# A change to a kernel

A Trainium2 kernel in raw Bass. Each change is traced through the code before it is run; then its result is given, and at the end why.

## The inputs

From the reference program:

~~~python
kernel_name = 'mk_decoder_postln_d1_seqx_r8_cb0b83'
~~~

The reference program's inputs, by name, type and shape:

~~~text
x: float32 [4, 256, 256]
ctx_1024: float32 [4, 256, 128]
L0_attn_Wq: float32 [2048, 256]
L0_attn_Wk: float32 [2048, 256]
L0_attn_Wv: float32 [2048, 256]
L0_attn_Wa: float32 [2048, 256]
L0_attn_ba: float32 [2048]
L0_attn_Wb: float32 [16, 256]
L0_attn_bb: float32 [16]
L0_attn_Wg: float32 [2048, 256]
L0_attn_Wo: float32 [256, 2048]
L0_attn_qc_w: float32 [2048, 1, 4]
L0_attn_qc_b: float32 [2048]
L0_attn_kc_w: float32 [2048, 1, 4]
L0_attn_kc_b: float32 [2048]
L0_attn_vc_w: float32 [2048, 1, 4]
L0_attn_vc_b: float32 [2048]
L0_attn_ln_g: float32 [128]
L0_attn_ln_b: float32 [128]
L0_xattn_in_proj_w: float32 [256, 128]
L0_xattn_conv_w: float32 [256, 1, 4]
L0_xattn_conv_b: float32 [256]
L0_xattn_x_proj_w: float32 [40, 256]
L0_xattn_dt_proj_w: float32 [256, 8]
L0_xattn_dt_proj_b: float32 [256]
L0_xattn_A_log: float32 [256, 16]
L0_xattn_D: float32 [256]
L0_ffn_w1: float32 [1024, 256]
L0_ffn_w2: float32 [1024, 256]
L0_ffn_w3: float32 [256, 1024]
~~~

## The kernel

This version passes the check below. Parts that the changes do not touch are left out, as marked.

~~~python
from contextlib import ExitStack
import numpy as np
import concourse.bass as bass
from concourse import mybir
ALU = mybir.AluOpType
ACT = mybir.ActivationFunctionType
F32 = mybir.dt.float32
BF16 = mybir.dt.bfloat16
AX = mybir.AxisListType.X
P = 128
B, S, HID = 4, 256, 256
T = B * S
H, D = 16, 128
SCALE = D ** -0.5
HG = 4
G = H // HG
NB = HG * B
KT = HID // P
TAPS = 4
EPS = 1e-5
N8 = S // 8
NV = 3 * TAPS + 4
def flat(ap):
    return ap.rearrange("p s b -> p (s b)") if len(ap.shape) == 3 else ap.rearrange("p k s b -> p k (s b)")
def lowbit(n):
    return n & -n
RING = 6
def plan_attention():
# ... lines 29 to 31 left out
        mid = 8 * (n + 1)
# ... lines 33 to 36 left out
        mid = 8 * (n + 1)
# ... lines 38 to 57 left out
STEPS, GRAMS, MERGES, AHEAD, WITHIN = plan_attention()
STEP = {s: i for i, s in enumerate(STEPS)}
GRAM = {g: i for i, g in enumerate(GRAMS)}
MERGE = {a: j for j, a in enumerate(MERGES)}
def merge_step(j):
    mid, q = MERGES[j]
    return STEP[(mid, lowbit(mid), q)]
def gram_taker(g):
    return "vec" if g[0] == "block" else "act"
def taken_by(i):
    e = gram_taker(GRAMS[i])
    return e, sum(gram_taker(g) == e for g in GRAMS[:i + 1])
def masked_by_pool(j):
    return lowbit(MERGES[j][0]) <= 16
def pool_masks(j):
    return sum(masked_by_pool(i) for i in range(j + 1))
RESCALE = []
# ... lines 75 to 80 left out
Y_ORDER = [(half, b) for half in range(S // P) for b in range(B)]
RESCALED = {mid: i + 1 for i, mid in enumerate(RESCALE)}
def free(ap, offset, dims):
    return bass.AP(ap.tensor, ap.offset + offset, [ap.ap[0]] + dims)
def pairs(t, hl):
    return t[:, :, hl * B:hl * B + B].rearrange("p s b -> p b s")
def columns(block, m, q):
    return block.rearrange("p s b -> p (s b)")[:, q::m // 8]
def attention(nc, ctx, d, sb, sem, bank, c):
    xT = sb("xT", [P, KT, T])
    wall = sb("wall", [P, HG, 4, KT, D])
    wbT = sb("wbT", [P, KT, H])
    vec = sb("vec", [P, HG, NV])
    bb = sb("bb", [P, H])
    wo = sb("wo", [P, HG, HID])
    lnv = sb("lnv", [P, 2])
    K = sb("K", [P, S, NB])
    KQ = sb("KQ", [P, 2, S, NB])
    W = sb("W", [P, S, NB])
    A = sb("A", [P, S, NB])
    RP = sb("RP", [P, 2, S, NB])
    V = sb("V", [P, NB * S + 64])
    V4 = sb("V4", [P, 8, NB])
    E = sb("E", [P, 2, 2, 4, 4 * NB])
    C5 = sb("C5", [P, 2, 2, 5 * NB])
    GH = sb("GH", [P, 2, 2, 4, 4, NB])
# ... lines 107 to 112 left out
    VT = sb("VT", [P, 2, P])
    tot = {m: sb(f"tot{m}", [P, S // m, NB]) for m in (4, 8, 16, 32, 64, 128)}
    tot[2] = RP[:, 0, 0:S // 2, :]
    yacc, cst = c.x1, c.cst
    Vr = V[:, 0:NB * S].rearrange("p (s b) -> p s b", b=NB)
    Kf, Of = (t.rearrange("p s b -> p (s b)") for t in (K[:, :, :], RP[:, 1]))
    RAW = B * (S + TAPS - 1)
    raw = [V[:, i * RAW:(i + 1) * RAW].rearrange("p (b s) -> p b s", b=B) for i in range(2)]
    sq = [RP[:, 0].rearrange("p s b -> p (s b)")[:, i * 512:(i + 1) * 512] for i in range(2)]
    sd = V
    BD, GM, TR, RR = bank[0:2], bank[2:4], bank[4:6], bank[6:8]
    PJ = [GM[0], GM[1], TR[0], TR[1]]
    bands = c.ps[:, 0:2 * 512].rearrange("p (x k u f) -> p x k u f", x=2, k=2, u=4)
    bandps = [t[:, :].rearrange("p (k u f) -> p k u f", k=2, u=4) for t in BD]
    s_in = sem("inputs_loaded")
    s_wts = sem("weights_loaded")
    s_arr = sem("engines_arrived")
    s_go = sem("next_group")
    names = ["proj_done", "proj_taken", "conv_done", "silu_done", "decay_ready", "beta_ready",
             "kq_ready", "w_ready", "pads_zero", "gram_done", "gram_vec", "gram_act", "gram_pool", "band_done",
             "gh_ready", "decays_ready", "v4_ready", "v_ready", "turn_done", "turned",
             "merge_done", "merged", "rescaled", "o_ready", "mean_done", "centred", "squared",
             "var_done", "ln_ready", "std_ready", "scaled", "affine_done", "norm_ready", "gate_done", "gate_ready", "y_done", "y_added",
             "dve_step", "pool_step", "affine_ready", "wts_used"]
    q = {n: sem(n) for n in names}
    s_x1 = sem("x1_step")
    s_x1s = sem("x1_std")
    s_const = sem("constants_set")
    c.s_x1, c.s_go = s_x1, s_go
    all_group_sems = [q[n] for n in names]
    NA = 2 * HG * 2
    def item_of(j):
        if j < NA:
            return j // 4, 3 + (j // 2) % 2, j % 2
        j -= NA
        return j // 6, 2 - (j // 2) % 3, j % 2
    NJ = 5 * HG * 2
    def sync_prog(sp):
        sp.dma_start(xT[:, :, :], d["xT"].rearrange("(k p) t -> p k t", p=P)).then_inc(s_in, 16)
        sp.dma_start(wbT[:, :, :], d["wbT"].rearrange("(k p) h -> p k h", p=P)).then_inc(s_in, 16)
        sp.dma_start(bb[:, :], d["bb"].partition_broadcast(P)).then_inc(s_in, 16)
        sp.dma_start(lnv[:, :], d["lnv"]).then_inc(s_in, 16)
        sp.dma_start(cst[:, :], d["cst"]).then_inc(s_in, 16)
        with sp.Fori(0, G) as g:
            sp.dma_start(vec[:, :, :], d["vec"][g]).then_inc(s_wts, 16)
            for hl in range(HG):
                sp.dma_start(wall[:, hl], d["wall"][g, hl]).then_inc(s_wts, 16)
            sp.dma_start(wo[:, :, :], d["wo"][g]).then_inc(s_wts, 16)
            sp.wait_ge(q["proj_done"], NJ)
            sp.dma_start(wall[:, :, 0], d["wg"][g]).then_inc(s_wts, 16)
            sp.wait_ge(s_arr, 4)
            for s_ in all_group_sems + [s_wts, s_arr]:
                sp.sem_clear(s_)
            sp.sem_inc(s_go, 1)
    def group_end(eng, g):
        eng.drain().then_inc(s_arr, 1)
        eng.wait_ge(s_go, g + 1)
    def pe_prog(pe):
        ident = cst[:, 0:P]
        ones = c.ones
        pe.wait_ge(s_in, 16 * 5)
        pe.wait_ge(s_const, 2)
        with pe.Fori(0, G) as g:
            pe.wait_ge(s_wts, 16 * (HG + 2))
            for j in range(NJ):
                hl, mat, half = item_of(j)
                if j >= 4:
                    pe.wait_ge(q["proj_taken"], j - 3)
                for kt in range(KT):
                    if mat < 4:
                        lhs = wall[:, hl, mat, kt, :]
                    else:
                        lhs = c.wbg[:, hl, kt:kt + 1].broadcast_to([P, P])
                    if mat == 4 and kt == 0 and j == item0_beta:
                        pe.wait_ge(q["wts_used"], 1)
                    mm = pe.matmul(PJ[j % 4][:, :], lhs, xT[:, kt, 512 * half:512 * half + 512],
                                   start=(kt == 0), stop=(kt == KT - 1))
                mm.then_inc(q["proj_done"], 1)
            pe.wait_ge(q["proj_taken"], NJ)
            pe.wait_ge(q["kq_ready"], HG)
            pe.wait_ge(q["silu_done"], 3 * HG)
            def gram(i):
                kind, at = GRAMS[i]
                if i >= 2:
                    e, k = taken_by(i - 2)
                    pe.wait_ge(q["gram_" + e], k)
                mid, qi = (8 * at, 0) if kind == "block" else MERGES[at]
                m = 8 if kind == "block" else lowbit(mid)
                tau = mid if kind == "block" else mid - m
                kk = columns(K[:, tau:tau + m, :], m, qi)
                qq = KQ[:, :, mid:mid + m, qi::m // 8]
                out = GM[i % 2][:, 0:256].rearrange("p (k t b) -> p k t b", k=2, t=m)
                pe.matmul(out, kk, qq, start=True, stop=True).then_inc(q["gram_done"], 1)
            def band(n):
                pe.wait_ge(q["gram_vec"], n + 1)
                if n:
                    pe.wait_ge(q["gh_ready"], n)
                for x in range(2):
                    for u in range(4):
                        mm = pe.matmul(bandps[x][:, :, u, NB * u:],
                                       cst[:, SEL + 4 * x + u:SEL + 4 * x + u + 1].broadcast_to([P, P]),
                                       gm8[:, n % 2, :, NB * (4 * x + u):NB * (4 * x + 4)],
                                       start=(u == 0), stop=(u == 3), skip_group_check=True)
                mm.then_inc(q["band_done"], 1)
            def turn(s):
                mid, m, qi = STEPS[s]
                if m == 4:
                    pe.wait_ge(q["v4_ready"], mid // 8 + 1)
                    src = columns(V4[:, :, :], 8, 0)
                else:
                    if qi == 0:
                        pe.wait_ge(q["v_ready"], mid // 8)
                    src = columns(Vr[:, mid - m:mid, :], m, qi)
                if s >= 2:
                    pe.wait_ge(q["turned"], s - 1)
                pe.transpose(TR[s % 2][:, 0:P], src, ident).then_inc(q["turn_done"], 1)
# ... lines 229 to 269 left out
            for j in range(2 * HG):
# ... lines 271 to 274 left out
                for kt in range(KT):
                    mm = pe.matmul(TR[j % 2][:, :], wall[:, j // 2, 0, kt, :],
                                   xT[:, kt, 512 * (j % 2):512 * (j % 2) + 512],
                                   start=(kt == 0), stop=(kt == KT - 1))
                mm.then_inc(q["gate_done"], 1)
            pe.wait_ge(q["o_ready"], N8)
            def mean(i):
                if i >= 2:
                    pe.wait_ge(q["centred"], i - 1)
                pe.matmul(BD[i % 2][:, :], ones, Of[:, 512 * i:512 * i + 512],
                          start=True, stop=True).then_inc(q["mean_done"], 1)
            def var(i):
                pe.wait_ge(q["squared"], i + 1)
                if i >= 2:
                    pe.wait_ge(q["ln_ready"], i - 1)
                pe.matmul(GM[i % 2][:, :], ones, sq[i % 2],
                          start=True, stop=True).then_inc(q["var_done"], 1)
            mean(0)
            for i in range(8):
# ... lines 294 to 297 left out
            for i, (half, b_) in enumerate(Y_ORDER):
                pe.wait_ge(q["norm_ready"], 4 * half + 4)
                if i >= 2:
                    pe.wait_ge(q["y_added"], i - 1)
                for hl in range(HG):
                    mm = pe.matmul(RR[i % 2][:, 0:HID], RP[:, 1, P * half:P * half + P, hl * B + b_],
                                   wo[:, hl, :], start=(hl == 0), stop=(hl == HG - 1))
                mm.then_inc(q["y_done"], 1)
            group_end(pe, g)
    item0_beta = [j for j in range(NJ) if item_of(j)[1] == 4][0]
    def act_prog(act):
        act.wait_ge(s_in, 16 * 5)
        act.wait_ge(s_const, 2)
        with act.Fori(0, G) as g:
            act.wait_ge(s_wts, 16 * (HG + 2))
            act.wait_ge(q["pads_zero"], 1)
            for j in range(NA):
                hl, mat, half = item_of(j)
                act.wait_ge(q["proj_done"], j + 1)
                dst, bias = (A[:, :, :], vec[:, hl, NV - 1:NV]) if mat == 3 else (KQ[:, 0], c.bbg[:, hl:hl + 1])
                act.activation(pairs(dst, hl)[:, 2 * half:2 * half + 2, :],
                               PJ[j % 4][:, :].rearrange("p (b s) -> p b s", b=2), ACT.Sigmoid, bias=bias)\
                   .then_inc(q["proj_taken"], 1)
            def silu(i):
                hl, mat = i // 3, 2 - i % 3
                act.wait_ge(q["conv_done"], i + 1)
                dst = conv_dst(hl, mat)
                act.activation(dst, dst, ACT.Silu, bias=vec[:, hl, 3 * TAPS + mat:3 * TAPS + mat + 1])\
                   .then_inc(q["silu_done"], 1)
            for j in range(NA, NJ):
# ... lines 328 to 333 left out
                act.copy(raw[i % 2][:, 2 * half:2 * half + 2, TAPS - 1:], ps)\
                   .then_inc(q["affine_ready"], 1)
                act.activation(conv_dst(hl, mat)[:, 2 * half:2 * half + 2, :], ps, ACT.Copy,
                               scale=vec[:, hl, TAPS * mat + 3:TAPS * mat + 4])\
                   .then_inc(q["proj_taken"], 1)
                if half == 1 and i >= 1:
                    silu(i - 1)
            silu(3 * HG - 1)
            def gram_out(j):
# ... lines 343 to 348 left out
                if masked_by_pool(j):
                    act.copy(gmM[:, j % RING, :], GM[i % 2][:, 0:256]).then_inc(q["gram_act"], 1)
                    return
                for b_ in range(nb):
# ... lines 353 to 357 left out
            def grams_out(js):
                for j in js:
                    gram_out(j)
            def turn_out(s):
                act.wait_ge(q["turn_done"], s + 1)
                if s >= 2:
                    act.wait_ge(q["merge_done"], s - 1)
                act.copy(VT[:, s % 2, :], TR[s % 2][:, 0:P]).then_inc(q["turned"], 1)
# ... lines 366 to 405 left out
            group_end(act, g)
    def conv_dst(hl, mat):
        return pairs([KQ[:, 1], K[:, :, :], W[:, :, :]][mat], hl)
    def dve_prog(dve):
        mask8 = cst[:, 128:384]
        cnt = [0]
        def step(ins):
            ins.then_inc(q["dve_step"], 1)
            cnt[0] += 1
        def done():
            dve.wait_ge(q["dve_step"], cnt[0])
        for x in range(2):
            dve.memset(BD[x][:, :], 0.0)
        dve.memset(c.ones, 1.0 / P)
        dve.memset(c.eps5, EPS).then_inc(s_const, 1)
        dve.wait_ge(s_in, 16 * 5)
        dve.wait_ge(s_const, 2)
        with dve.Fori(0, G) as g:
            cnt[0] = 0
            dve.wait_ge(s_wts, 16 * (HG + 2))
            for i in range(3 * HG):
                hl, mat = i // 3, 2 - i % 3
                dve.wait_ge(q["proj_taken"], NA + 2 * i + 2)
                dve.wait_ge(q["affine_ready"], 2 * i + 2)
                dst = conv_dst(hl, mat)
                for k in range(TAPS - 1):
# ... lines 432 to 444 left out
            def mask_block(n):
                dve.wait_ge(q["gram_done"], GRAM[("block", n)] + 1)
                if n >= 2:
                    dve.wait_ge(q["merge_done"], STEP[(8 * (n - 2) + 4, 4, 0)] + 1)
                dve.tensor_tensor(gm8[:, n % 2].rearrange("p k f -> p (k f)"),
                                  GM[GRAM[("block", n)] % 2][:, 0:256], mask8, ALU.mult)\
                   .then_inc(q["gram_vec"], 1)
            def weigh_keys(n):
                dve.wait_ge(q["band_done"], n + 1)
                dve.wait_ge(q["decays_ready"], n + 1)
                step(dve.tensor_tensor(GH[:, 0].rearrange("p x u t b -> p x u (t b)")[:, :, 0:3, NB:],
                                       bands[:, :, 0, 0:3, NB:], E[:, n % 2, :, 0:3, 0:3 * NB], ALU.mult))
            def weigh_queries(n):
                dve.tensor_tensor(GH[:, 1].rearrange("p x u t b -> p x (u t b)"),
                                  bands[:, :, 1].rearrange("p x u f -> p x (u f)"),
                                  E[:, n % 2].rearrange("p x u f -> p x (u f)"), ALU.mult)\
                   .then_inc(q["gh_ready"], 1)
# ... lines 462 to 481 left out
            def to_end(dst, n, x):
                t = 8 * n + 4 * x
                return dve.tensor_tensor(dst, W[:, t:t + 4, :], E[:, n % 2, x, :, 3 * NB:], ALU.mult)
            def weigh_outputs(n):
                uu = free(W[:, 8 * n:8 * n + 1, :], 0, [[NB, 8], [0, 4], [1, NB]])
                step(dve.tensor_tensor(prod[:, :, :, :],
                                       GH[:, 1].rearrange("p x u t b -> p (x u) t b"), uu, ALU.mult))
            def sum_outputs():
                step(dve.tensor_reduce(red[:, :, :], prod[:, :, :, :].rearrange("p (x u) t b -> p x (t b) u", x=2),
                                       AX, ALU.add))
            def outputs(n):
                t = 8 * n
                dve.tensor_tensor(RP[:, 1, t:t + 8, :].rearrange("p (x t) b -> p x (t b)", x=2),
                                  red[:, :, :], pend[:, n % 2, :, 1], ALU.add).then_inc(q["o_ready"], 1)
# ... lines 496 to 554 left out
            def centre(i):
                o = Of[:, 512 * i:512 * i + 512]
                dve.wait_ge(q["mean_done"], i + 1)
                dve.tensor_tensor(o, o, BD[i % 2][:, :], ALU.subtract).then_inc(q["centred"], 1)
            def scale(i):
                o = Of[:, 512 * i:512 * i + 512]
                dve.wait_ge(q["std_ready"], i + 1)
                dve.wait_ge(q["centred"], i + 1)
                dve.tensor_tensor(o, o, sd[:, 512 * i:512 * i + 512], ALU.mult).then_inc(q["scaled"], 1)
            def gate(i):
                o = Of[:, 512 * i:512 * i + 512]
                dve.wait_ge(q["affine_done"], i + 1)
                dve.wait_ge(q["gate_ready"], 8)
                dve.tensor_tensor(o, o, Kf[:, 512 * i:512 * i + 512], ALU.mult).then_inc(q["norm_ready"], 1)
            for i in range(8):
                centre(i)
# ... lines 571 to 582 left out
    def pool_prog(pool):
        mask8, mask16 = cst[:, 128:384], cst[:, 384:640]
        cnt = [0]
        def step(ins):
            ins.then_inc(q["pool_step"], 1)
            cnt[0] += 1
            pool.wait_ge(q["pool_step"], cnt[0])
        pool.memset(E[:, :, :, :, :], 0.0)
        pool.memset(V4[:, :, :], 0.0)
        pool.memset(C5[:, :, :, 0:NB], 1.0).then_inc(s_pm, 1)
        pool.wait_ge(s_pm, 1)
        ins = pool.memset(free(E[:, 0, 0, 0, 0:1], 0, [[256, 4], [64 + NB, 4], [1, NB]]), 1.0)
        ins.then_inc(s_const, 1)
        pool.wait_ge(s_const, 2)
        pool.wait_ge(s_in, 16 * 5)
        with pool.Fori(0, G) as g:
            cnt[0] = 0
            for i in range(2):
                ins = pool.memset(raw[i][:, :, 0:TAPS - 1], 0.0)
            ins.then_inc(q["pads_zero"], 1)
            pool.tensor_copy(c.wbg, wbT[:, :, bass.ds(g * HG, HG)].rearrange("p k h -> p h k"))
            pool.tensor_copy(c.bbg, bb[:, bass.ds(g * HG, HG)]).then_inc(q["wts_used"], 1)
            pool.wait_ge(q["proj_taken"], NA)
            prev = A
            for m in (2, 4, 8, 16, 32, 64, 128):
                step(pool.tensor_tensor(tot[m][:, :, :], prev[:, 0::2, :], prev[:, 1::2, :], ALU.mult))
                prev = tot[m]
            for hl in range(HG):
                pool.wait_ge(q["silu_done"], 3 * hl + 1)
                w = pairs(W[:, :, :], hl)
                pool.tensor_tensor(w, w, pairs(KQ[:, 0], hl), ALU.mult).then_inc(q["w_ready"], 1)
            def decays(n):
                if n >= 2:
# ... lines 616 to 619 left out
                def pair(off, k):
                    return free(e, off * NB, [[256, 2], [64 + NB, k], [1, NB]])
                def dec(off, k):
                    return free(a, (t0 + off) * NB, [[4 * NB, 2], [NB, k], [1, NB]])
# ... lines 624 to 630 left out
            def rescale(mid):
                m = lowbit(mid)
                par = mid - m
                pool.wait_ge(q["merged"], STEP[(par, lowbit(par), 0)] + max(1, lowbit(par) // 8))
                reg = RP[:, :, mid:mid + m, :]
                t = free(tot[m][:, par // m:par // m + 1, :], 0, [[0, 2], [0, m], [1, NB]])
                ins = pool.tensor_tensor(reg, reg, t, ALU.mult)
                ins.then_inc(q["rescaled"], 1)
            def mask_merges(js):
                for j in js:
                    if masked_by_pool(j):
                        pool.wait_ge(q["gram_act"], j + 1)
                        pool.tensor_tensor(gmM[:, j % RING, :], gmM[:, j % RING, :],
                                           mask8 if lowbit(MERGES[j][0]) == 8 else mask16, ALU.mult)\
                            .then_inc(q["gram_pool"], 1)
# ... lines 646 to 653 left out
                    rescale(mid)
                if n + 1 < N8:
                    mask_merges(AHEAD[n])
            group_end(pool, g)
    s_pm = sem("pool_memsets")
    return sync_prog, pe_prog, act_prog, dve_prog, pool_prog, s_in, s_x1, s_x1s
def layernorm(dve, c, s_step, s_std, y):
    n = 0
    def step(ins):
        nonlocal n
        ins.then_inc(s_step, 1)
        n += 1
        dve.wait_ge(s_step, n)
    for tb in range(T // P):
        dve.bn_stats(c.stats[:, tb, :], y[:, tb, :]).then_inc(s_step, 1)
        n += 1
    dve.wait_ge(s_step, n)
    for tb in range(T // P):
        dve.bn_aggr(c.mv[:, tb, :], c.stats[:, tb, :]).then_inc(s_step, 1)
        n += 1
    dve.wait_ge(s_std, 1)
    step(dve.reciprocal(c.rstd[:, :], c.rstd[:, :]))
    for tb in range(T // P):
        dve.tensor_scalar(y[:, tb, :], y[:, tb, :], c.mv[:, tb, 0:1], c.rstd[:, tb:tb + 1],
                          ALU.subtract, ALU.mult).then_inc(s_step, 1)
        n += 1
LN_STEPS = 2 * (T // P)
LN_ALL = LN_STEPS + 1 + T // P
N = 16
DM = 128
R = 8
BC = 2 * N
ET = HID // P
MV = TAPS + 3 + N
FF = 4 * HID
FT = FF // P
NT = T // P
MAGIC = 1.5 * 2.0 ** 23
LOG1P = [1.0 / (2 * k + 1) for k in range(1, 7)]
def mamba(nc, d, sb, sem, bank, c):
    ctxT = sb("ctxT", [P, T])
    winT = sb("winT", [P, HID])
    xpT = sb("xpT", [P, ET, R + 3 * BC])
# ... lines 697 to 701 left out
    parts = sb("m_parts", [P, T], BF16)
    pick = sb("m_pick", [P, BC], BF16)
# ... lines 704 to 713 left out
    rest = s2[:, 0:T]
    part = s[:, 0:T // 2].bitcast(BF16)
# ... lines 716 to 722 left out
    NIN = 5
    def loads(sp):
        sp.dma_start(ctxT[:, :], d["ctxT"]).then_inc(q["m_in"], 16)
        sp.dma_start(winT[:, :], d["winT"]).then_inc(q["m_in"], 16)
        sp.dma_start(xpT[:, :, :], d["xpT"].rearrange("(k p) r -> p k r", p=P)).then_inc(q["m_in"], 16)
        sp.dma_start(dtT[0:R, :], d["dtT"]).then_inc(q["m_in"], 16)
        sp.dma_start(mv[:, :, :], d["mvec"]).then_inc(q["m_in"], 16)
    def pe_prog(pe):
# ... lines 731 to 738 left out
        for cols, rows, first in ((slice(R, R + 3 * BC), 3 * BC, 4), (slice(0, R), R, 6)):
            for half in range(2):
                for et in range(ET):
                    mm = pe.matmul(bank[first + half][0:rows, :], xpT[:, et, cols],
                                   uf[:, et * T + 512 * half:et * T + 512 * half + 512],
                                   start=(et == 0), stop=(et == ET - 1))
                mm.then_inc(q["m_xd_done"], 1)
        pe.wait_ge(q["m_xd_ready"], 2)
        pe.wait_ge(q["m_taps"], 4)
        for et in range(ET):
            for half in range(2):
                pe.matmul(bank[2 * et + half][:, :], dtT[0:R, P * et:P * et + P],
                          xd[0:R, 512 * half:512 * half + 512], start=True, stop=True)\
                  .then_inc(q["m_dt_done"], 1)
        pe.wait_ge(q["m_act"], 2 * ET)
        pe.wait_ge(q["m_parts_ready"], 3)
        with pe.Fori(0, ET) as et:
            for n in range(N):
                pe.wait_ge(q["m_bc_free"], et * N + (n + 1))
                for k in range(2):
                    row = N * k + n
                    for half in range(2):
                        mm = pe.matmul(bank[4 * (n % 2) + 2 * k + half][:, :],
                                       pick[0:3 * BC, row:row + 1].broadcast_to([3 * BC, P]),
                                       parts[0:3 * BC, 512 * half:512 * half + 512], start=True, stop=True)
                mm.then_inc(q["m_bc_done"], 1)
        pe.wait_ge(q["m_hC"], ET * N)
        for tb in range(NT):
            b_, j = tb // 2, tb % 2
            pe.wait_ge(q["m_gated"], NT)
            for et in range(ET):
                o = et * T + b_ * S + j * P
                mm = pe.transpose(bank[tb][:, et * P:et * P + P], y[:, o:o + P], ident)
            mm.then_inc(q["m_turn"], 1)
    def act_prog(act):
        act.wait_ge(q["m_in"], 16 * NIN)
        act.wait_ge(q["m_pads"], 1)
        for et in range(ET):
            for half in range(2):
                i = 2 * et + half
                act.wait_ge(q["m_proj"], i + 1)
                ps = bank[i][:, :].rearrange("p (b s) -> p b s", b=2)
                act.copy(raw[:, et, 2 * half:2 * half + 2, TAPS - 1:], ps).then_inc(q["m_taps"], 1)
                act.activation(u[:, et, 2 * half:2 * half + 2, :], ps, ACT.Copy,
                               scale=mv[:, et, TAPS - 1:TAPS]).then_inc(q["m_taps"], 1)
        for et in range(ET):
            act.wait_ge(q["m_conv"], et + 1)
            act.activation(u[:, et], u[:, et], ACT.Silu, bias=mv[:, et, TAPS:TAPS + 1])\
               .then_inc(q["m_u_ready"], 1)
        act.copy(pick[0:3 * BC, :], c.cst[0:3 * BC, PICK:PICK + BC]).then_inc(q["m_bc_raw"], 1)
        act.wait_ge(q["m_xd_done"], 2)
        act.copy(rest[0:3 * BC, :], c.ps[0:3 * BC, 4 * 512:6 * 512]).then_inc(q["m_bc_raw"], 1)
        act.copy(parts[0:3 * BC, :], c.ps[0:3 * BC, 4 * 512:6 * 512]).then_inc(q["m_bc_raw"], 1)
        act.wait_ge(q["m_xd_done"], 4)
        for half in range(2):
            act.copy(xd[0:R, 512 * half:512 * half + 512], bank[6 + half][0:R, :]).then_inc(q["m_xd_ready"], 1)
        for et in range(ET):
            act.wait_ge(q["m_dt_done"], 2 * et + 2)
            sl = slice(et * T, (et + 1) * T)
            bias = mv[:, et, TAPS + 1:TAPS + 2]
            for half in range(2):
                sh = slice(et * T + 512 * half, et * T + 512 * half + 512)
                act.activation(dt[:, sh], bank[2 * et + half][:, :], ACT.Relu, bias=bias)\
                   .then_inc(q["m_A"], 1)
                act.activation(e[:, sh], bank[2 * et + half][:, :], ACT.Abs, bias=bias)\
                   .then_inc(q["m_act"], 1)
        act.wait_ge(q["m_act"], 2 * ET)
        act.activation(e[:, :], e[:, :], ACT.Exp, scale=-1.0).then_inc(q["m_act"], 1)
        act.activation(negA[:, :].rearrange("p (e n) -> p e n", e=ET), mv[:, :, TAPS + 3:], ACT.Exp)\
           .then_inc(q["m_act"], 1)
        act.wait_ge(q["m_dt_ready"], 2)
        with act.Fori(0, ET) as et:
            for n in range(N):
                act.wait_ge(q["m_dA_free"], et * N + (n + 1))
                src = dt[:, bass.ds(et * T, T)].rearrange("p (b s) -> p b s", b=B)
                act.activation(dA[:, n % 2, :, 1:], src[:, :, 1:], ACT.Exp,
                               scale=negA[:, bass.ds(et * N + n, 1)]).then_inc(q["m_dA"], 1)
        act.wait_ge(c.s_x1, LN_ALL)
        act.activation(zs[:, :, :], c.x1[:, :, :], ACT.Silu).then_inc(q["m_zs"], 1)
    def dve_prog(dve):
        cnt = [0]
        def step(ins):
            ins.then_inc(q["m_step"], 1)
            cnt[0] += 1
            dve.wait_ge(q["m_step"], cnt[0])
# ... lines 824 to 831 left out
            ins.then_inc(q["m_conv"], 1)
        for et in range(ET):
            dve.wait_ge(q["m_u_ready"], et + 1)
            dve.tensor_scalar(y[:, et * T:(et + 1) * T], uf[:, et * T:(et + 1) * T],
                              mv[:, et, TAPS + 2:TAPS + 3], None, ALU.mult).then_inc(q["m_hC_free"], 1)
        dve.wait_ge(q["m_bc_raw"], 3)
        step(dve.tensor_tensor(rest[BC:2 * BC, :], rest[BC:2 * BC, :], parts[BC:2 * BC, :], ALU.subtract))
        step(dve.tensor_tensor(rest[2 * BC:3 * BC, :], rest[2 * BC:3 * BC, :], parts[2 * BC:3 * BC, :],
                               ALU.subtract))
        dve.tensor_copy(parts[BC:2 * BC, :], rest[BC:2 * BC, :]).then_inc(q["m_parts_ready"], 1)
        step(dve.tensor_copy(part[2 * BC:3 * BC, :], rest[2 * BC:3 * BC, :]))
        step(dve.tensor_tensor(rest[2 * BC:3 * BC, :], rest[2 * BC:3 * BC, :], part[2 * BC:3 * BC, :],
                               ALU.subtract))
        dve.tensor_copy(parts[2 * BC:3 * BC, :], rest[2 * BC:3 * BC, :]).then_inc(q["m_parts_ready"], 2)
        dve.wait_ge(q["m_act"], 2 * ET + 2)
        step(dve.tensor_scalar(s[:, :], e[:, :], 2.0, None, ALU.add))
        step(dve.reciprocal(s[:, :], s[:, :]))
        step(dve.tensor_tensor(s[:, :], s[:, :], e[:, :], ALU.mult))
        step(dve.tensor_tensor(s2[:, :], s[:, :], s[:, :], ALU.mult))
        step(dve.tensor_scalar(e[:, :], s2[:, :], LOG1P[-1], None, ALU.mult))
# ... lines 852 to 854 left out
        step(dve.scalar_tensor_tensor(out=e[:, :], in0=e[:, :], scalar=1.0, in1=s[:, :],
                                      op0=ALU.add, op1=ALU.mult))
        dve.wait_ge(q["m_A"], 2 * ET)
        dve.scalar_tensor_tensor(out=dt[:, :], in0=e[:, :], scalar=2.0, in1=dt[:, :],
                                 op0=ALU.mult, op1=ALU.add).then_inc(q["m_dt_ready"], 1)
        dve.tensor_scalar(negA[:, :], negA[:, :], -1.0, None, ALU.mult).then_inc(q["m_dt_ready"], 1)
        dve.wait_ge(q["m_dt_ready"], 2)
        dve.tensor_tensor(du[:, :], dt[:, :], uf, ALU.mult).then_inc(q["m_du"], 1)
# ... lines 863 to 896 left out
    def pool_prog(pool):
        pool.memset(raw[:, :, :, 0:TAPS - 1], 0.0).then_inc(q["m_pads"], 1)
        pool.wait_ge(q["m_hC_free"], 2)
        with pool.Fori(0, ET) as et:
            for n in range(N):
                pool.wait_ge(q["m_hC"], et * N + (n + 1))
                pool.sem_inc(q["m_seen"], 1)
                ys = y[:, bass.ds(et * T, T)]
                pool.tensor_tensor(ys, ys, hC[:, n % 2], ALU.add).then_inc(q["m_acc"], 1)
                pool.wait_ge(q["m_acc"], et * N + (n + 1))
                pool.sem_inc(q["m_hC_free"], 1)
    return loads, pe_prog, act_prog, dve_prog, pool_prog
def ffn(nc, d, sb, sem, bank, c):
# ... lines 910 to 932 left out
    TP = bank[4][:, :].bitcast(BF16)
    def loads(sp):
        sp.dma_start(wf["w1"][:, :].rearrange("p (k f) -> p k f", k=KT),
                     d["w1T"].rearrange("(k p) f -> p k f", p=P)).then_inc(q["w"], 16)
        sp.dma_start(wf["w2"][:, :].rearrange("p (k f) -> p k f", k=KT),
                     d["w2T"].rearrange("(k p) f -> p k f", p=P)).then_inc(q["w"], 16)
        sp.dma_start(wf["w3"][:, :].rearrange("p (k f) -> p k f", k=FT),
                     d["w3T"].rearrange("(k p) f -> p k f", p=P)).then_inc(q["w"], 16)
    def w_act(act):
        act.wait_ge(q["w"], 48)
        for i, k in enumerate(("w1", "w2", "w3")):
            if i:
                act.wait_ge(q["wsum"], i)
            act.activation(junk, wf[k][:, :], ACT.Abs, accum_out=wsum[:, i:i + 1]).then_inc(q["wsum"], 1)
        act.copy(identb[:, :], c.cst[:, 0:P]).then_inc(q["const"], 1)
    def w_pe(pe):
        pe.wait_ge(q["wsum"], 3)
        pe.matmul(bank[0][:, 0:3], c.ones, wsum[:, :], start=True, stop=True).then_inc(q["wmean"], 1)
    def w_dve(dve):
        n = 0
        def step(ins):
            nonlocal n
            ins.then_inc(q["wstep"], 1)
            n += 1
            dve.wait_ge(q["wstep"], n)
# ... lines 958 to 964 left out
    def root(pool, dst, src, scale, eps, signal):
        pool.tensor_scalar(dst, src, scale, eps, ALU.mult, ALU.add).then_inc(q["pool"], 1)
# ... lines 967 to 982 left out
    def quantise(dve, dst, work, src, r, s_, step):
        step(dve.tensor_scalar(work, src, r, s_, ALU.mult, ALU.mult))
        step(dve.tensor_scalar(work, work, MAGIC, MAGIC + 127, ALU.add, ALU.min))
        return dve.tensor_scalar(dst, work, MAGIC - 128, MAGIC, ALU.max, ALU.subtract)
    def dve_prog(dve):
        n = 0
        def step(ins):
            nonlocal n
            ins.then_inc(q["step"], 1)
            n += 1
            dve.wait_ge(q["step"], n)
# ... lines 994 to 1009 left out
        def front(tb):
            at = (lambda a: a[:, tb:tb + 1]) if isinstance(tb, int) else (lambda a: a[:, bass.ds(tb, 1)])
            k = [0]
            K_ = 7
            def hstep(ins):
                ins.then_inc(q["hstep"], 1)
                k[0] += 1
                dve.wait_ge(q["hstep"], tb * K_ + k[0])
# ... lines 1018 to 1031 left out
        def back(tb):
            at = (lambda a: a[:, tb:tb + 1]) if isinstance(tb, int) else (lambda a: a[:, bass.ds(tb, 1)])
            xt = x2[:, :, :].rearrange("p n h -> p (n h)")[:, bass.ds(tb * HID, HID)]
            dve.wait_ge(q["y"], tb + 1)
            dve.scalar_tensor_tensor(out=xt, in0=bank[5][:, 0:HID], scalar=at(d3), in1=xt,
                                     op0=ALU.mult, op1=ALU.add).then_inc(q["x3"], 1)
            dve.wait_ge(q["x3"], tb + 1)
            dve.sem_inc(q["y_free"], 1)
# ... lines 1040 to 1044 left out
    def act_prog(act):
        act.wait_ge(c.s_x2, LN_ALL)
        for tb in range(NT):
            if tb:
                act.wait_ge(q["ssq"], tb)
            act.activation(hsq[:, 0:HID], c.x1[:, tb, :], ACT.Square, accum_out=ssq[:, tb:tb + 1])\
               .then_inc(q["ssq"], 1)
        for tb in range(NT):
            act.wait_ge(q["turn"], tb + 1)
            src = bank[6 + tb % 2][:, :].bitcast(BF16)[:, 0:KT * P].rearrange("p (k t) -> p k t", k=KT)
            act.copy(xqT[:, :, P * tb:P * tb + P], src).then_inc(q["xqT"], 1)
        def front(tb):
            act.wait_ge(q["h"], tb + 1)
            act.activation(s1[:, :], c.ps[:, 0:1024], ACT.Silu, scale=d1[:, bass.ds(tb, 1)])\
               .then_inc(q["silu"], 1)
            act.wait_ge(q["hb"], tb + 1)
            act.activation(hsq[:, :], hb[:, :], ACT.Square, accum_out=hss)\
               .then_inc(q["hssq"], 1)
            act.wait_ge(q["hturn"], tb + 1)
            act.copy(hqT[:, :], TP).then_inc(q["hqT"], 1)
        act.wait_ge(q["step"], 6)
        with act.Fori(0, NT) as tb:
            front(tb)
    def pe_prog(pe):
# ... lines 1069 to 1079 left out
        def up(tb):
            pe.wait_ge(q["h_free"], tb + 1)
            for i, k in enumerate(("w1", "w2")):
                for half in range(2):
                    for kt in range(KT):
                        mm = pe.matmul(bank[2 * i + half][:, :],
                                       xqT[:, :, :].rearrange("p k t -> p (k t)")[:, bass.ds(tb * P + kt * T, P)],
                                       wq[k][:, kt * FF + 512 * half:kt * FF + 512 * half + 512],
                                       start=(kt == 0), stop=(kt == KT - 1))
            mm.then_inc(q["h"], 1)
        def down(tb):
            pe.wait_ge(q["hq"], tb + 1)
            for j in range(FT):
                mm = pe.transpose(TP[:, j * P:j * P + P], hq[:, j * P:j * P + P], identb[:, :])
            mm.then_inc(q["hturn"], 1)
            pe.wait_ge(q["hqT"], tb + 1)
            pe.wait_ge(q["y_free"], tb + 1)
            for j in range(FT):
                mm = pe.matmul(bank[5][:, 0:HID], hqT[:, j * P:j * P + P], wq["w3"][:, j * HID:j * HID + HID],
                               start=(j == 0), stop=(j == FT - 1))
            mm.then_inc(q["y"], 1)
        up(0)
        with pe.Fori(0, NT - 1) as tb:
# ... lines 1103 to 1106 left out
SEL = 640
KEEP = {32: SEL + 8, 64: SEL + 12}
PICK = SEL + 14
NCST = PICK + BC
class Shared:
    pass
def build(nc, d, out):
    with ExitStack() as ctx:
        def alloc(stack):
            return lambda name, shape, dt=F32: stack.enter_context(nc.sbuf_tensor(name, shape, dt))
        def sem(name):
            return ctx.enter_context(nc.semaphore(name))
        sb = alloc(ctx)
        c = Shared()
        c.ps = ctx.enter_context(nc.psum_tensor("psum", [P, 8 * 512], F32))
        bank = [c.ps[:, 512 * i:512 * i + 512] for i in range(8)]
        c.x1 = sb("x1", [P, T // P, HID])
        c.cst = sb("cst", [P, NCST])
        c.small = sb("small", [P, 24])
        c.onesT = sb("ones", [P, P])
        c.ones = c.onesT[:, :]
        c.wbg = c.small[:, 0:2 * HG].rearrange("p (h k) -> p h k", k=2)
        c.bbg = c.small[:, 8:8 + HG]
        c.eps5 = c.small[:, 12:13]
        c.stats = sb("stats", [P, T // P, 6])
        c.mv = sb("mv", [P, T // P, 2])
        c.rstd = sb("rstd", [P, T // P])
        c.s_tok = sem("x_tokens_loaded")
        c.s_x2, s_x2s = sem("x2_step"), sem("x2_std")
# ... lines 1136 to 1143 left out
        def root(act, s_step, s_std):
            act.wait_ge(s_step, LN_STEPS)
            act.activation(c.rstd[:, :], c.mv[:, :, 1], ACT.Sqrt, bias=c.eps5).then_inc(s_std, 1)
        @block.sync
        def _(sp):
            sp.dma_start(c.x1[:, :, :], d["x"].rearrange("(n p) h -> p n h", p=P)).then_inc(c.s_tok, 16)
            a_sync(sp)
            m_load(sp)
            f_load(sp)
            sp.wait_ge(s_x3, LN_ALL)
            sp.dma_start(out.rearrange("b s h -> (b s) h").rearrange("(n p) h -> p n h", p=P),
                         c.x1[:, :, :]).then_inc(s_out, 16)
            sp.wait_ge(s_out, 16)
        @block.tensor
        def _(pe):
            a_pe(pe)
            m_pe(pe)
            pe.wait_ge(c.s_x2, 1)
            w_pe(pe)
            f_pe(pe)
        @block.scalar
        def _(act):
            a_act(act)
            root(act, s_x1, s_x1s)
            w_act(act)
            m_act(act)
            root(act, c.s_x2, s_x2s)
            f_act(act)
            root(act, s_x3, s_x3s)
        @block.vector
        def _(dve):
            a_dve(dve)
            m_dve(dve)
            layernorm(dve, c, c.s_x2, s_x2s, c.x1)
            w_dve(dve)
            f_dve(dve)
            layernorm(dve, c, s_x3, s_x3s, c.x1)
        @block.gpsimd
        def _(pool):
            a_pool(pool)
            m_pool(pool)
            f_pool(pool)
def shape_constants():
    p = np.arange(P)
    cst = np.zeros((P, NCST), np.float32)
    cst[:, 0:P] = np.eye(P)
    for off, m in ((128, 8), (384, 16)):
        nb = P // m
        blk = np.broadcast_to((p[:, None] % nb == np.arange(nb)[None, :])[:, None, None, :], (P, 2, m, nb))
        cst[:, off:off + 256] = blk.reshape(P, 256) * np.float32(SCALE)
    for u in range(8):
        cst[:, SEL + u] = p // NB == u
    for m, off in KEEP.items():
        cst[:, off:off + P // m] = (p[:, None] % (P // m) == np.arange(P // m)[None, :]) * np.float32(SCALE)
    cst[:, PICK:] = (p[:, None] % BC == np.arange(BC)[None, :])
    return cst
def kernel(**inp):
    import concourse.bacc as _bacc
    from concourse import mybir as _mybir
    from concourse.bass_utils import run_bass_kernel_spmd as _run
    a = {k: np.asarray(v) for k, v in inp.items()}
    x = a["x"].reshape(T, HID)
    ws = [a["L0_attn_" + n].reshape(G, HG, D, KT, P) for n in ("Wq", "Wk", "Wv", "Wa")]
    wall = np.stack(ws, axis=2).transpose(0, 1, 5, 2, 4, 3)
    vecs = [a[f"L0_attn_{n}c_w"].reshape(G, HG, D, TAPS) for n in "qkv"]
    vecs += [a["L0_attn_" + n].reshape(G, HG, D, 1) for n in ("qc_b", "kc_b", "vc_b", "ba")]
    vec = np.concatenate(vecs, axis=3).transpose(0, 2, 1, 3)
    arrays = {
        "x": x,
        "xT": x.T,
        "wall": wall,
        "wg": a["L0_attn_Wg"].reshape(G, HG, D, KT, P).transpose(0, 4, 1, 3, 2),
        "wbT": a["L0_attn_Wb"].T,
        "bb": a["L0_attn_bb"],
        "vec": vec,
        "wo": a["L0_attn_Wo"].T.reshape(G, HG, D, HID).transpose(0, 2, 1, 3),
        "lnv": np.stack([a["L0_attn_ln_g"], a["L0_attn_ln_b"]], axis=1),
        "cst": shape_constants(),
        "ctxT": a["ctx_1024"].reshape(T, DM).T,
        "winT": a["L0_xattn_in_proj_w"].T,
        "xpT": np.concatenate([a["L0_xattn_x_proj_w"][:R]] + 3 * [a["L0_xattn_x_proj_w"][R:]]).T,
        "dtT": a["L0_xattn_dt_proj_w"].T,
        "mvec": np.concatenate([
            a["L0_xattn_conv_w"].reshape(ET, P, TAPS), a["L0_xattn_conv_b"].reshape(ET, P, 1),
            a["L0_xattn_dt_proj_b"].reshape(ET, P, 1), a["L0_xattn_D"].reshape(ET, P, 1),
            a["L0_xattn_A_log"].reshape(ET, P, N)], axis=2).transpose(1, 0, 2),
        "w1T": a["L0_ffn_w1"].T,
        "w2T": a["L0_ffn_w2"].T,
        "w3T": a["L0_ffn_w3"].T,
    }
    nc = _bacc.Bacc("TRN2", target_bir_lowering=False, num_devices=1)
    arrays = {"in_" + k: np.ascontiguousarray(v) for k, v in arrays.items()}
    d = {k[3:]: nc.dram_tensor(k, v.shape, _mybir.dt.from_np(v.dtype), kind="ExternalInput").ap()
         for k, v in arrays.items()}
    out = nc.dram_tensor("out", (B, S, HID), F32, kind="ExternalOutput").ap()
    build(nc, d, out)
    r = _run(nc, [arrays], core_ids=[0])
    return r.results[0]["out"]
~~~

## The check

Each version is built for the chip and then run in the instruction-level simulator with its race detector on. The run must end, and the outputs must be finite and agree with the reference within bounds. A version can fail by a data race, a semaphore race, a deadlock, NaN or inf, wrong values, a read of memory that it has not written, or a refusal by the build. The simulator fills memory that was never written with NaN and refuses most reads of bytes that still belong to an earlier tile.

## Change 1, to the kernel above

~~~diff
--- before.py
+++ after.py
@@ -19,6 +19,9 @@
 TAPS = 4
 EPS = 1e-5
 N8 = S // 8
+N = 16
+BC = 2 * N
+SPLIT = 6
 NV = 3 * TAPS + 4
 def flat(ap):
     return ap.rearrange("p s b -> p (s b)") if len(ap.shape) == 3 else ap.rearrange("p k s b -> p k (s b)")
@@ -89,9 +92,11 @@
 def attention(nc, ctx, d, sb, sem, bank, c):
     xT = sb("xT", [P, KT, T])
     wall = sb("wall", [P, HG, 4, KT, D])
-    wbT = sb("wbT", [P, KT, H])
+    wbT = sb("wbT", [P, KT, 3 * BC])
     vec = sb("vec", [P, HG, NV])
-    bb = sb("bb", [P, H])
+    bb = sb("bb", [P, 1])
+    beta = sb("beta", [P, T], BF16)
+    pick = sb("pick", [P, HG], BF16)
     wo = sb("wo", [P, HG, HID])
     lnv = sb("lnv", [P, 2])
     K = sb("K", [P, S, NB])
@@ -120,6 +125,8 @@
     raw = [V[:, i * RAW:(i + 1) * RAW].rearrange("p (b s) -> p b s", b=B) for i in range(2)]
     sq = [RP[:, 0].rearrange("p s b -> p (s b)")[:, i * 512:(i + 1) * 512] for i in range(2)]
     sd = V
+    b_rest = V[:, 0:T]
+    b_part = V[:, T:T + T // 2].bitcast(BF16)
     BD, GM, TR, RR = bank[0:2], bank[2:4], bank[4:6], bank[6:8]
     PJ = [GM[0], GM[1], TR[0], TR[1]]
     bands = c.ps[:, 0:2 * 512].rearrange("p (x k u f) -> p x k u f", x=2, k=2, u=4)
@@ -133,11 +140,12 @@
              "gh_ready", "decays_ready", "v4_ready", "v_ready", "turn_done", "turned",
              "merge_done", "merged", "rescaled", "o_ready", "mean_done", "centred", "squared",
              "var_done", "ln_ready", "std_ready", "scaled", "affine_done", "norm_ready", "gate_done", "gate_ready", "y_done", "y_added",
-             "dve_step", "pool_step", "affine_ready", "wts_used"]
+             "dve_step", "pool_step", "affine_ready", "picked"]
     q = {n: sem(n) for n in names}
     s_x1 = sem("x1_step")
     s_x1s = sem("x1_std")
     s_const = sem("constants_set")
+    s_bproj, s_braw, s_bsplit = sem("beta_projected"), sem("beta_raw"), sem("beta_split")
     c.s_x1, c.s_go = s_x1, s_go
     all_group_sems = [q[n] for n in names]
     NA = 2 * HG * 2
@@ -150,7 +158,7 @@
     def sync_prog(sp):
         sp.dma_start(xT[:, :, :], d["xT"].rearrange("(k p) t -> p k t", p=P)).then_inc(s_in, 16)
         sp.dma_start(wbT[:, :, :], d["wbT"].rearrange("(k p) h -> p k h", p=P)).then_inc(s_in, 16)
-        sp.dma_start(bb[:, :], d["bb"].partition_broadcast(P)).then_inc(s_in, 16)
+        sp.dma_start(bb[0:3 * BC, :], d["bb"]).then_inc(s_in, 16)
         sp.dma_start(lnv[:, :], d["lnv"]).then_inc(s_in, 16)
         sp.dma_start(cst[:, :], d["cst"]).then_inc(s_in, 16)
         with sp.Fori(0, G) as g:
@@ -172,21 +180,27 @@
         ones = c.ones
         pe.wait_ge(s_in, 16 * 5)
         pe.wait_ge(s_const, 2)
+        for half in range(2):
+            for kt in range(KT):
+                mm = pe.matmul(BD[half][0:3 * BC, :], wbT[:, kt, :], xT[:, kt, 512 * half:512 * half + 512],
+                               start=(kt == 0), stop=(kt == KT - 1))
+            mm.then_inc(s_bproj, 1)
         with pe.Fori(0, G) as g:
             pe.wait_ge(s_wts, 16 * (HG + 2))
             for j in range(NJ):
                 hl, mat, half = item_of(j)
                 if j >= 4:
                     pe.wait_ge(q["proj_taken"], j - 3)
-                for kt in range(KT):
-                    if mat < 4:
-                        lhs = wall[:, hl, mat, kt, :]
-                    else:
-                        lhs = c.wbg[:, hl, kt:kt + 1].broadcast_to([P, P])
-                    if mat == 4 and kt == 0 and j == item0_beta:
-                        pe.wait_ge(q["wts_used"], 1)
-                    mm = pe.matmul(PJ[j % 4][:, :], lhs, xT[:, kt, 512 * half:512 * half + 512],
-                                   start=(kt == 0), stop=(kt == KT - 1))
+                if mat < 4:
+                    for kt in range(KT):
+                        mm = pe.matmul(PJ[j % 4][:, :], wall[:, hl, mat, kt, :],
+                                       xT[:, kt, 512 * half:512 * half + 512],
+                                       start=(kt == 0), stop=(kt == KT - 1))
+                else:
+                    pe.wait_ge(s_bsplit, SPLIT)
+                    pe.wait_ge(q["picked"], 1)
+                    mm = pe.matmul(PJ[j % 4][:, :], pick[0:3 * BC, hl:hl + 1].broadcast_to([3 * BC, P]),
+                                   beta[0:3 * BC, 512 * half:512 * half + 512], start=True, stop=True)
                 mm.then_inc(q["proj_done"], 1)
             pe.wait_ge(q["proj_taken"], NJ)
             pe.wait_ge(q["kq_ready"], HG)
@@ -304,20 +318,26 @@
                                    wo[:, hl, :], start=(hl == 0), stop=(hl == HG - 1))
                 mm.then_inc(q["y_done"], 1)
             group_end(pe, g)
-    item0_beta = [j for j in range(NJ) if item_of(j)[1] == 4][0]
     def act_prog(act):
         act.wait_ge(s_in, 16 * 5)
         act.wait_ge(s_const, 2)
+        act.wait_ge(s_bproj, 2)
+        b2 = c.ps[0:3 * BC, 0:2 * 512]
+        act.activation(b_rest[0:3 * BC, :], b2, ACT.Sigmoid, bias=bb[0:3 * BC, :]).then_inc(s_braw, 1)
+        act.activation(beta[0:3 * BC, :], b2, ACT.Sigmoid, bias=bb[0:3 * BC, :]).then_inc(s_braw, 1)
         with act.Fori(0, G) as g:
             act.wait_ge(s_wts, 16 * (HG + 2))
             act.wait_ge(q["pads_zero"], 1)
             for j in range(NA):
                 hl, mat, half = item_of(j)
                 act.wait_ge(q["proj_done"], j + 1)
-                dst, bias = (A[:, :, :], vec[:, hl, NV - 1:NV]) if mat == 3 else (KQ[:, 0], c.bbg[:, hl:hl + 1])
-                act.activation(pairs(dst, hl)[:, 2 * half:2 * half + 2, :],
-                               PJ[j % 4][:, :].rearrange("p (b s) -> p b s", b=2), ACT.Sigmoid, bias=bias)\
-                   .then_inc(q["proj_taken"], 1)
+                dst = pairs(A[:, :, :] if mat == 3 else KQ[:, 0], hl)[:, 2 * half:2 * half + 2, :]
+                ps = PJ[j % 4][:, :].rearrange("p (b s) -> p b s", b=2)
+                if mat == 3:
+                    act.activation(dst, ps, ACT.Sigmoid, bias=vec[:, hl, NV - 1:NV])\
+                       .then_inc(q["proj_taken"], 1)
+                else:
+                    act.copy(dst, ps).then_inc(q["proj_taken"], 1)
             def silu(i):
                 hl, mat = i // 3, 2 - i % 3
                 act.wait_ge(q["conv_done"], i + 1)
@@ -414,12 +434,14 @@
             cnt[0] += 1
         def done():
             dve.wait_ge(q["dve_step"], cnt[0])
-        for x in range(2):
-            dve.memset(BD[x][:, :], 0.0)
         dve.memset(c.ones, 1.0 / P)
         dve.memset(c.eps5, EPS).then_inc(s_const, 1)
         dve.wait_ge(s_in, 16 * 5)
         dve.wait_ge(s_const, 2)
+        dve.wait_ge(s_braw, 2)
+        for x in range(2):
+            dve.memset(BD[x][:, :], 0.0)
+        split_rows(dve, beta, b_rest, b_part, s_bsplit)
         with dve.Fori(0, G) as g:
             cnt[0] = 0
             dve.wait_ge(s_wts, 16 * (HG + 2))
@@ -600,8 +622,8 @@
             for i in range(2):
                 ins = pool.memset(raw[i][:, :, 0:TAPS - 1], 0.0)
             ins.then_inc(q["pads_zero"], 1)
-            pool.tensor_copy(c.wbg, wbT[:, :, bass.ds(g * HG, HG)].rearrange("p k h -> p h k"))
-            pool.tensor_copy(c.bbg, bb[:, bass.ds(g * HG, HG)]).then_inc(q["wts_used"], 1)
+            pool.tensor_copy(pick[0:3 * BC, :], cst[0:3 * BC, bass.ds(g * HG + PICK, HG)])\
+                .then_inc(q["picked"], 1)
             pool.wait_ge(q["proj_taken"], NA)
             prev = A
             for m in (2, 4, 8, 16, 32, 64, 128):
@@ -657,6 +679,22 @@
             group_end(pool, g)
     s_pm = sem("pool_memsets")
     return sync_prog, pe_prog, act_prog, dve_prog, pool_prog, s_in, s_x1, s_x1s
+def split_rows(dve, parts, rest, part, signal):
+    n = 0
+    def step(ins):
+        nonlocal n
+        ins.then_inc(signal, 1)
+        n += 1
+        dve.wait_ge(signal, n)
+    mid, low = slice(BC, 2 * BC), slice(2 * BC, 3 * BC)
+    dve.tensor_tensor(rest[mid, :], rest[mid, :], parts[mid, :], ALU.subtract).then_inc(signal, 1)
+    n += 1
+    step(dve.tensor_tensor(rest[low, :], rest[low, :], parts[low, :], ALU.subtract))
+    dve.tensor_copy(parts[mid, :], rest[mid, :]).then_inc(signal, 1)
+    n += 1
+    step(dve.tensor_copy(part[low, :], rest[low, :]))
+    step(dve.tensor_tensor(rest[low, :], rest[low, :], part[low, :], ALU.subtract))
+    dve.tensor_copy(parts[low, :], rest[low, :]).then_inc(signal, 1)
 def layernorm(dve, c, s_step, s_std, y):
     n = 0
     def step(ins):
@@ -679,10 +717,8 @@
         n += 1
 LN_STEPS = 2 * (T // P)
 LN_ALL = LN_STEPS + 1 + T // P
-N = 16
 DM = 128
 R = 8
-BC = 2 * N
 ET = HID // P
 MV = TAPS + 3 + N
 FF = 4 * HID
@@ -751,7 +787,7 @@
                           xd[0:R, 512 * half:512 * half + 512], start=True, stop=True)\
                   .then_inc(q["m_dt_done"], 1)
         pe.wait_ge(q["m_act"], 2 * ET)
-        pe.wait_ge(q["m_parts_ready"], 3)
+        pe.wait_ge(q["m_parts_ready"], SPLIT)
         with pe.Fori(0, ET) as et:
             for n in range(N):
                 pe.wait_ge(q["m_bc_free"], et * N + (n + 1))
@@ -835,14 +871,7 @@
             dve.tensor_scalar(y[:, et * T:(et + 1) * T], uf[:, et * T:(et + 1) * T],
                               mv[:, et, TAPS + 2:TAPS + 3], None, ALU.mult).then_inc(q["m_hC_free"], 1)
         dve.wait_ge(q["m_bc_raw"], 3)
-        step(dve.tensor_tensor(rest[BC:2 * BC, :], rest[BC:2 * BC, :], parts[BC:2 * BC, :], ALU.subtract))
-        step(dve.tensor_tensor(rest[2 * BC:3 * BC, :], rest[2 * BC:3 * BC, :], parts[2 * BC:3 * BC, :],
-                               ALU.subtract))
-        dve.tensor_copy(parts[BC:2 * BC, :], rest[BC:2 * BC, :]).then_inc(q["m_parts_ready"], 1)
-        step(dve.tensor_copy(part[2 * BC:3 * BC, :], rest[2 * BC:3 * BC, :]))
-        step(dve.tensor_tensor(rest[2 * BC:3 * BC, :], rest[2 * BC:3 * BC, :], part[2 * BC:3 * BC, :],
-                               ALU.subtract))
-        dve.tensor_copy(parts[2 * BC:3 * BC, :], rest[2 * BC:3 * BC, :]).then_inc(q["m_parts_ready"], 2)
+        split_rows(dve, parts, rest, part, q["m_parts_ready"])
         dve.wait_ge(q["m_act"], 2 * ET + 2)
         step(dve.tensor_scalar(s[:, :], e[:, :], 2.0, None, ALU.add))
         step(dve.reciprocal(s[:, :], s[:, :]))
@@ -1125,8 +1154,6 @@
         c.small = sb("small", [P, 24])
         c.onesT = sb("ones", [P, P])
         c.ones = c.onesT[:, :]
-        c.wbg = c.small[:, 0:2 * HG].rearrange("p (h k) -> p h k", k=2)
-        c.bbg = c.small[:, 8:8 + HG]
         c.eps5 = c.small[:, 12:13]
         c.stats = sb("stats", [P, T // P, 6])
         c.mv = sb("mv", [P, T // P, 2])
@@ -1197,6 +1224,10 @@
         cst[:, off:off + P // m] = (p[:, None] % (P // m) == np.arange(P // m)[None, :]) * np.float32(SCALE)
     cst[:, PICK:] = (p[:, None] % BC == np.arange(BC)[None, :])
     return cst
+def thrice(rows):
+    out = np.zeros((3, BC) + rows.shape[1:], rows.dtype)
+    out[:, :rows.shape[0]] = rows
+    return out.reshape((3 * BC,) + rows.shape[1:])
 def kernel(**inp):
     import concourse.bacc as _bacc
     from concourse import mybir as _mybir
@@ -1213,15 +1244,15 @@
         "xT": x.T,
         "wall": wall,
         "wg": a["L0_attn_Wg"].reshape(G, HG, D, KT, P).transpose(0, 4, 1, 3, 2),
-        "wbT": a["L0_attn_Wb"].T,
-        "bb": a["L0_attn_bb"],
+        "wbT": thrice(a["L0_attn_Wb"]).T,
+        "bb": thrice(a["L0_attn_bb"][:, None]),
         "vec": vec,
         "wo": a["L0_attn_Wo"].T.reshape(G, HG, D, HID).transpose(0, 2, 1, 3),
         "lnv": np.stack([a["L0_attn_ln_g"], a["L0_attn_ln_b"]], axis=1),
         "cst": shape_constants(),
         "ctxT": a["ctx_1024"].reshape(T, DM).T,
         "winT": a["L0_xattn_in_proj_w"].T,
-        "xpT": np.concatenate([a["L0_xattn_x_proj_w"][:R]] + 3 * [a["L0_xattn_x_proj_w"][R:]]).T,
+        "xpT": np.concatenate([a["L0_xattn_x_proj_w"][:R], thrice(a["L0_xattn_x_proj_w"][R:])]).T,
         "dtT": a["L0_xattn_dt_proj_w"].T,
         "mvec": np.concatenate([
             a["L0_xattn_conv_w"].reshape(ET, P, TAPS), a["L0_xattn_conv_b"].reshape(ET, P, 1),
~~~

### Trace

1. The diff, hunk by hunk.
   - Constants: `N`, `BC` move up; `SPLIT = 6` is new.
   - SBUF: `wbT` becomes [128, 2, 96], `bb` becomes [128, 1], and `beta` [128, 1024] and `pick` [128, 4] are new, both BF16.
   - Views: `b_rest = V[:, 0:T]`, and `b_part` over `V[:, T:T + T // 2]`.
   - Semaphores: `wts_used` becomes `picked`; `s_bproj`, `s_braw`, `s_bsplit` are new and are not in the cleared list.
   - Sync: the `bb` load goes to 96 partitions.
   - PE: a prologue projects beta into `BD`; `mat == 4` items use `pick` and `beta`.
   - ACT: two Sigmoids in a prologue; a copy for the beta items.
   - DVE: the `BD` memsets move after `s_braw`; then `split_rows`.
   - Pool: one copy to `pick` replaces two.
   - Mamba: its split uses the shared `split_rows`, and PE waits for `SPLIT`.
   - `build` and `kernel`: `wbg` and `bbg` go; `thrice` builds three zero-padded blocks of 32 rows.

2. Space. `wbT` grows from 2*16*4 = 128 B to 2*96*4 = 768 B. `bb` shrinks from 64 to 4 B, `beta` adds 2048 B and `pick` 8 B, so growth is about 2.6 KB per partition. Several allocations are left out, so no total can be formed. This stays open but small.

3. Names. `PICK` is a module constant read when the closures run, so its later definition is fine: SEL + 14 = 654. For g = 0 the slice is 654:658, for g = 3 it is 666:670, inside NCST = 686. Row p of column h is 1 where p % 32 == h, so three rows are summed per head. `thrice` puts head h at rows h, 32 + h and 64 + h. Heads 16 to 31 are padding: they yield 0.5, finite, and carry weight zero.

4. PE prologue. The output `BD[half][0:96, :]` is 512 fp32 in one bank with M = 96, and both operands are fp32 [128, ...]. `wbT` and `xT` are complete at `pe.wait_ge(s_in, 16 * 5)`. Each half increments `s_bproj` on its last matmul; matmuls complete in program order, so 2 means both are done. Legal and ordered.

5. ACT prologue. `act.wait_ge(s_bproj, 2)` precedes both reads of banks 0 and 1. `bb[0:3 * BC, :]` is a [96, 1] bias. Each activation increments `s_braw`. DVE waits for 2 before `dve.memset(BD[x][:, :], 0.0)`, so no engine shares these banks with ACT at once. Is the zeroing still ahead of the band matmuls? `band(0)` waits for `gram_vec`, produced by DVE after the memsets in program order and after the full wait chain of the split. That closes the move.

6. `split_rows` counts, with rows 32:64 and 64:96. Subtract mid gives 1, subtract low gives 2, and the wait is for 2. Copy mid gives 3, copy to `part` gives 4, wait 4. Subtract gives 5, wait 5. Copy low gives 6. Each wait equals the number issued, so it needs every increment. PE waits for 6 = `SPLIT`. The result is high, middle and low BF16 parts, the same arithmetic as before in mamba. There the old total was 1 + 2 = 3 and is now 6, matched by `pe.wait_ge(q["m_parts_ready"], SPLIT)`. The DVE `m_step` count drops by four; its own helper counts relatively. Parts of `dve_prog` are left out, and no printed line of another engine waits on `m_step`.

7. The beta items. `pe.wait_ge(s_bsplit, SPLIT)` and `pe.wait_ge(q["picked"], 1)` precede the BF16 by BF16 matmul over K = 96. `pick` is written by Pool at the group's start and PE reads it before its own arrival, so the next group's rewrite is behind `s_go`. `picked` is cleared with the others after four arrivals. No fault.

8. Who else touches V while it holds the scratch? RAW = 4 * 259 = 1036, so `raw[0]` is V columns 0:1036 and `raw[1]` is 1036:2072. The pads of `raw[0]` are columns 0:3, 259:262, 518:521 and 777:780, all inside `b_rest` (0:1024). The pads of `raw[1]` start at 1036:1039 and 1295:1298, inside `b_part` (1024:1536).

9. Who writes the pads, and when? Pool, at the head of group 0: `ins = pool.memset(raw[i][:, :, 0:TAPS - 1], 0.0)`, on all 128 partitions, so rows 0 to 95 coincide with ACT's write and rows 32 to 95 with DVE's. The lines before it on Pool are printed: it waits for `s_pm` 1, `s_const` 2 and `s_in` 80. None of these follows `s_braw` or `s_bsplit`. `s_const` reaches 2 from DVE's `c.eps5` memset and Pool's own memset, both before PE even begins the beta projection.

10. Does another edge order them the other way? ACT's write `act.activation(b_rest[0:3 * BC, :], ...)` waits for `s_in`, `s_const` and `s_bproj`; no Pool signal after the pad memset is included. ACT's `act.wait_ge(q["pads_zero"], 1)` comes only after both prologue activations. DVE's split comes behind `s_in`, `s_const` and `s_braw`, none of which includes a Pool signal after the pad memset. So Pool's write of V columns 0:3 and ACT's write of the same bytes are unordered, and so are Pool's writes against DVE's reads and writes. This is a data race on every schedule.

11. Its effect on values. Pool needs no matmul, so its pads will probably be zeroed first; ACT then writes sigmoids over columns 0:3 and `pads_zero` stands satisfied. In group 0 the convolutions would read nonzero history there. That would also give wrong values, yet the race is met earlier.

12. ACT's later writes to `raw`: `act.copy(raw[i % 2]...)` comes after item 2 (`mat == 4`) has been projected, and PE issued that only at `s_bsplit` 6. Those are ordered after the split. In later groups the prologue is over. The race is confined to the pads.

13. Weighing. The build shows no refused operand in the printed lines, and the semaphore counts meet. The certain fault is the unordered Pool memset against the ACT prologue write in V, with wrong convolution pads as a later consequence. The forecast is a data race, found when the second of these accesses runs.

Verdict before the run: it fails with a data race (chance of passing: 4 in 100).

### Result

The version failed with a data race.

~~~text
RaceCondition: Single-core race (core 0)
WRITE(V) without proper synchronization with prior op WRITE(V) which is Pool instruction #9, but this WRITE is only synchronized with Pool instructions through #8.
Prior Instruction I-5833 :  PL Memset out=[dt.float32@V_set:[[4160, 128], [259, 4], [1, 3]]] mode=Const constant=0 
Current Instruction I-1936 : ACT Activation wait:S[beta_projected]>=2 out=[dt.float32@V_set:[[4160, 96], [1, 1024]]] in=[dt.float32@psum_set:[[4096, 96], [1, 1024]], dt.float32@bb_set:[[1, 96], [1, 1]], 1, 0] func=ActivationFunctionType.Sigmoid  update:S[beta_raw]++1
~~~

## Trying a fix

Steps 9 and 10 found this fault: Pool instruction #9 is the `raw[0]` pad memset, steps 259 by 3, and the ACT write is the `b_rest` Sigmoid behind `beta_projected` 2. Pool has to wait until `split_rows` is finished, which also frees `b_part`.

~~~diff
--- before.py
+++ after.py
@@ -618,4 +618,5 @@
         pool.wait_ge(s_const, 2)
         pool.wait_ge(s_in, 16 * 5)
+        pool.wait_ge(s_bsplit, SPLIT)
         with pool.Fori(0, G) as g:
             cnt[0] = 0
~~~

All six increments of `s_bsplit` follow both ACT Sigmoids through `s_braw`, so both pad memsets come after every scratch access, and `pads_zero` then covers zeros. No deadlock follows: Pool has already given its `s_const` increment, and PE, ACT and DVE reach the sixth increment without `pads_zero` or `picked`. The semaphore is never cleared and no space is added. What remains is a second fault in left-out lines or in the new beta path. Chance of passing: 91 in 100.

The patched version passed the check.

The pass confirms that the wait for `SPLIT` orders both pad memsets behind the scratch in `V`, as the forecast said; the patched version was not run on a chip. This cures the fault. It gives up an overlap: in group 0 the copy to `pick`, which touches no scratch, now waits for the split too, and so does ACT's first projection item, through `pads_zero`, although a `mat == 3` item needs no beta. The change is otherwise whole.

## Why change 1 failed

The rule, from the code and the message: two engines that access the same bytes, at least one of them writing, need an order made by semaphores. The passing kernel had no beta scratch in `V`, so nothing in the prologue met the pads; its first writes of `raw` by ACT came after `pads_zero`.

A chip would likely be harmed (not run): the Trainium skill's overview says unsynchronised concurrent access to the same memory is a real hazard, and where Pool's zeros land first, scratch values left in the pads would enter group 0's convolution.

The trace in hindsight. The forecast before the first run was right. Steps 8 to 10 decided it, and they hold. The overlap of `b_part` (1024:1536) with the `raw[1]` pads at 1036:1039 and 1295:1298 is real too, but the message does not name it. The patched version keeps both overlaps and orders them, so the wrong pads of step 11 cannot arise either. The SBUF total left open in step 2, and the left-out parts of `dve_prog` noted in step 6, are settled as far as the check goes: the patched version keeps every new buffer and the shared split.

To carry over. When a prologue borrows a buffer as scratch, list every other access to that buffer, small pad memsets at the head of the loop included, and find the wait or chain of waits that orders each one with the scratch's writes and reads.
